# A change to a kernel

A Trainium2 kernel in raw Bass. Each change is traced through the code before it is run; then its result is given, and at the end why.

## The inputs

The reference program's inputs, by name, type and shape:

~~~text
x: float32 [8, 256, 256]
ctx_1024: float32 [8, 120, 256]
L0_xattn_Wq: float32 [256, 512]
L0_xattn_Wkv: float32 [256, 1024]
L0_xattn_null_kv: float32 [2, 64]
L0_xattn_ln_q_g: float32 [512]
L0_xattn_ln_q_b: float32 [512]
L0_xattn_ln_out_g: float32 [512]
L0_xattn_ln_out_b: float32 [512]
L0_xattn_Wout: float32 [512, 256]
L0_ffn_norm_weight: float32 [256]
L0_ffn_router_w: float32 [8, 256]
L0_ffn_router_b: float32 [8]
L0_ffn_fc1_w: float32 [8, 1024, 256]
L0_ffn_fc1_b: float32 [8, 1024]
L0_ffn_fc2_w: float32 [8, 256, 1024]
L0_ffn_fc2_b: float32 [8, 256]
~~~

## The kernel

This version passes the check below. Parts that the changes do not touch are left out, as marked.

~~~python
from contextlib import ExitStack
import concourse.bass as bass
from concourse import mybir
ALU = mybir.AluOpType
ACT = mybir.ActivationFunctionType
AX = mybir.AxisListType
F32 = mybir.dt.float32
F32R = mybir.dt.float32r
BF16 = mybir.dt.bfloat16
I32 = mybir.dt.int32
U32 = mybir.dt.uint32
P = 128
EPS = 1e-5
TOP_BIT = 30
FAR = 999.0
def steps(eng, n, stages, between=None):
    lag = max(l for l, _ in stages)
    head = lag + 2
    pairs = (n - max(0, *(-l for l, _ in stages)) - head) // 2
    def step(i):
        for l, stage in stages:
            if 0 <= i - l < n:
                stage(i - l, (i - l) % 2, (i - l) // 2)
    for i in range(head):
        step(i)
    if between:
        between()
    if pairs > 1:
        with eng.Fori(0, pairs) as j:
            for h in range(2):
                for l, stage in stages:
                    first = head + h - l
                    stage(2 * j + first, first % 2, j + first // 2)
    else:
        pairs = 0
    for i in range(head + 2 * pairs, n + lag):
        step(i)
def at_least(eng, sem, value):
    if isinstance(value, int) and value <= 0:
        return
    eng.wait_ge(sem, value)
def wait_apart(eng, sem, value, passes):
    at_least(eng, sem, value)
    if not isinstance(value, int):
        eng.sem_inc(passes)
def xattn_experts(nc, a, out, xn_dram):
    NB, NX, H = 8, 256, 256
    M = a["ctxT"].shape[-1]
    M1 = M + 1
    INNER = a["wq"].shape[-1]
    HEADS, HD = 8, INNER // 8
    C = INNER // P
    KH = H // P
    T = NB * NX
    NT = T // P
    E = a["w1T"].shape[0]
    FF = a["w1T"].shape[-1]
    FC = FF // P
    CAP = T // E
    CS = CAP // P
    ET = E * NT
    assert ET == P and CS == 2
    ctx = ExitStack()
    with ctx:
        def sb(name, shape, dt=F32):
            return ctx.enter_context(nc.sbuf_tensor(name, shape, dt))
        attention = ExitStack()
        def sba(name, shape, dt=F32):
            return attention.enter_context(nc.sbuf_tensor(name, shape, dt))
        def pb(name):
            return ctx.enter_context(nc.psum_tensor(name, [P, 512], F32))
        def sem(name):
            return ctx.enter_context(nc.semaphore(name))
        def sem2(name):
            return [sem(name + "_even"), sem(name + "_odd")]
        const = sb("const", [P, 5, P])
        ident, upper, group, before, ones = (const[:, i, :] for i in range(5))
        constb = sb("constb", [P, 4, P], BF16)
        identb, upperb, groupb, beforeb = (constb[:, i, :] for i in range(4))
        slots = sb("slots", [P, CAP])
        slotsb = sb("slotsb", [P, CAP], BF16)
        tokid = sb("tokid", [P, ET, 2])
        go = sb("go", [P, C])
        bo = sb("bo", [P, C])
        bout = sb("bout", [P, H])
        nw = sb("nw", [P, KH])
        rw = sb("rw", [P, KH, E])
        rb = sb("rb", [P, E])
        b1 = sb("b1", [P, E, FC])
        b2 = sb("b2", [P, E, H])
        nullk = sb("nullk", [P, C])
        nnullk = sb("nnullk", [P, C])
        mhalf = sb("mhalf", [P, 2])
        stat1 = sb("stat1", [P, 2, 6])
        mv1 = sb("mv1", [P, 2, 2])
        var1 = sb("var1", [P, 2, 1])
        r1 = sb("r1", [P, 2, 1])
        nm1 = sb("nm1", [P, 2, 1])
        x1 = sb("x1", [P, 2, H])
        xn = sb("xn", [P, 2, H])
        logit = sb("logit", [P, E, NT])
        lmax = sb("lmax", [P, NT])
        lsum = sb("lsum", [P, NT])
        lrec = sb("lrec", [P, NT])
        prob = sb("prob", [P, E, NT])
        probT = sb("probT", [P, P])
        hits = sb("hits", [P, 3, P], BF16)
        count = sb("count", [P, 3])
        passed = sb("passed", [P, 3])
        digit = sb("digit", [P, 1])
        digiti = sb("digiti", [P, 1], I32)
        weight = sb("weight", [P, 3])
        trial = sb("trial", [P, 2, 4], I32)
        more = sb("more", [P, TOP_BIT // 2, 4], I32)
        mask = sb("mask", [P, 2, P], BF16)
        maskT = sb("maskT", [P, 2, P], BF16)
        rows = sb("rows", [P, 2])
        rowsb = sb("rowsb", [P, 2, P], BF16)
        slotg = sb("slotg", [P, P])
        slote = sb("slote", [P, P])
        slot = sb("slot", [P, P])
        gate = sb("gate", [P, E, NT])
        gsum = sb("gsum", [P, NT])
        grec = sb("grec", [P, NT])
        gres = sb("gres", [P, ET])
        list5 = sb("list5", [P, ET, 5], BF16)
        ghm = sb("ghm", [P, 2, CS])
        ge = sb("ge", [P, 2, CS])
        listed = sb("listed", [P, 2, CS, 5])
        idx = sb("idx", [P, 2, CS], I32)
        w1 = sb("w1", [P, KH, FF])
        w2 = sb("w2", [P, FC, H])
        w1_hi = sb("w1_hi", [P, 2, KH, FF], F32R)
        w1_lo = sb("w1_lo", [P, 2, KH, FF], F32R)
        w2_hi = sb("w2_hi", [P, 2, FC, H], F32R)
        w2_lo = sb("w2_lo", [P, 2, FC, H], F32R)
        wk = sba("wk", [P, KH, INNER])
        wv = sba("wv", [P, KH, INNER])
        wq = sba("wq", [P, KH, INNER])
        wo = sba("wo", [P, C, H])
        bow = sba("bow", [P, C, P])
        gq = sba("gq", [P, INNER])
        bq = sba("bq", [P, INNER])
        wqsum = sba("wqsum", [P, KH])
        wqmean = sba("wqmean", [P, KH])
        cT = sba("cT", [P, 2, KH, M])
        nkmax0 = sba("nkmax0", [P, 2, C])
        nkmax = sba("nkmax", [P, 2, C])
        nulld = sba("nulld", [P, 2, C])
        kexp = sba("kexp", [P, 2, C, M1])
        ksum = sba("ksum", [P, 2, C])
        krec = sba("krec", [P, 2, C])
        keT = sba("keT", [M1, INNER])
        vs = sba("vs", [M1, 2, INNER])
        kv = sba("kv", [P, NB, C, P])
        xT = sba("xT", [P, 2, KH, P])
        xs = sba("xs", [P, 2, H])
        xr = sba("xr", [P, 2, H])
        statx = sba("statx", [P, 2, 6])
        squares = sba("squares", [P, 2, INNER], BF16)
        sumsq = sba("sumsq", [P, 2, 1])
        stato = sba("stato", [P, 2, 6])
        mvx = sba("mvx", [P, 2, 2])
        mvo = sba("mvo", [P, 2, 2])
        epsx = sba("epsx", [P, 2, 1])
        varq = sba("varq", [P, 2, 1])
        varo = sba("varo", [P, 2, 1])
        rq = sba("rq", [P, 2, 1])
        ro = sba("ro", [P, 2, 1])
        zq = sba("zq", [P, 2, INNER])
        nqmax = sba("nqmax", [P, 2, HEADS])
        qsum = sba("qsum", [P, 2, HEADS])
        qrec = sba("qrec", [P, 2, HEADS])
        qT = sba("qT", [P, INNER])
        os_ = sba("os", [P, 2, INNER])
        oT = sba("oT", [P, INNER])
        xnT = sba("xnT", [P, H])
        attention.close()
        onehot = sb("onehot", [P, NT, CAP], BF16)
        xe = sb("xe", [P, 2, CS, H])
        xeT_hi = sb("xeT_hi", [P, KH, CAP], F32R)
        xeT_lo = sb("xeT_lo", [P, KH, CAP], F32R)
        hm = sb("hm", [P, FC, CAP])
        hm_hi = sb("hm_hi", [P, FC, CAP], F32R)
        hm_lo = sb("hm_lo", [P, FC, CAP], F32R)
        yb = sb("yb", [P, 2, CS, H])
        ys = sb("ys", [P, 2, CS, H])
        bank = [pb(f"bank{i}") for i in range(8)]
        s_in = sem("s_in")
# ... lines 190 to 243 left out
        s_rank = sem("s_rank")
        s_sel = sem("s_sel")
        s_oh = sem("s_oh")
        s_il = sem("s_il")
        s_idx = sem("s_idx")
# ... lines 249 to 251 left out
        s_w1 = sem("s_w1")
        s_w2 = sem("s_w2")
        s_w1h = sem("s_w1h")
        s_w2h = sem("s_w2h")
        s_w1l = sem("s_w1l")
        s_w2l = sem("s_w2l")
# ... lines 258 to 260 left out
        s_hml = sem("s_hml")
        s_y = sem("s_y")
        s_yb = sem("s_yb")
        s_ys = sem("s_ys")
        s_sc = sem2("s_sc")
        s_pass_dve, s_pass_pool, s_pass_sp = sem("s_pass_dve"), sem("s_pass_pool"), sem("s_pass_sp")
        G = FC // 2
        def quarter(w, p, j):
            w = w[:] if p is None else w[:, p]
            rows, cols = w.shape[1], w.shape[2]
            if rows == KH:
                return w[:, j // 2, (j % 2) * (cols // 2):(j % 2 + 1) * (cols // 2)]
            return w[:, 2 * j:2 * j + 2, :]
        def bcast(ap, n):
            return ap.rearrange("(a n) -> a n", a=1).to_broadcast([P, n])
        PREP_BIAS = 1 + C
        PREP_GAIN = PREP_BIAS + 3 * KH + 1 + C
        PREP_DONE = PREP_GAIN + 1 + C + KH
        CONSTS = 8
        SM_PROB = 5
        ROUNDS = TOP_BIT // 2
        masks = bank[4][:, :].bitcast(BF16)
        SEL_RANKS, SEL_DONE = 2, 14
        def bit_counted(k):
            return 2 + 6 * k + 3
        BIT_MASKS = bit_counted(ROUNDS - 1) + 5
        early = ((wk[:], a["wk"]), (nullk[:], a["nullk"]), (wv[:], a["wv"]), (const[:], a["const"]))
# ... lines 288 to 294 left out
        def _(sp):
            def ctx_load(b, p, r):
                wait_apart(sp, s_v, b - 1, s_pass_sp)
                sp.dma_start(cT[:, p], a["ctxT"][b]).then_inc(s_ctx[p], 16)
            def w_load(e, p, r):
                wait_apart(sp, s_w1l, 4 * e, s_pass_sp)
                sp.dma_start(w1[:], a["w1T"][e]).then_inc(s_w1, 16)
                wait_apart(sp, s_w2l, 4 * e, s_pass_sp)
                sp.dma_start(w2[:], a["w2T"][e]).then_inc(s_w2, 16)
            def x_load(t, p, r):
                wait_apart(sp, s_eps, 3 * (t - 1), s_pass_sp)
                wait_apart(sp, s_q, t - 1, s_pass_sp)
                sp.dma_start(xT[:, p], a["xT"][r][:, :, p * P:(p + 1) * P]).then_inc(s_x[p], 16)
                sp.dma_start(xs[:, p], a["x"][r][p * P:(p + 1) * P, :]).then_inc(s_x[p], 16)
            ctx_load(0, 0, 0)
            for dst, src in early:
                sp.dma_start(dst, src).then_inc(s_in, 16)
            for p in range(2):
                sp.dma_start(vs[M:M1, p, :], a["nullv"]).then_inc(s_null, 16)
            ctx_load(1, 1, 0)
            for dst, src in middle:
                sp.dma_start(dst, src).then_inc(s_mid, 16)
            for t in range(2):
                x_load(t, t, 0)
            for dst, src in late:
                sp.dma_start(dst, src).then_inc(s_late, 16)
            w_load(0, 0, 0)
            steps(sp, NB - 2, [(0, lambda b, p, r: ctx_load(b + 2, p, r + 1))])
            def xr_load(t, p, r):
                wait_apart(sp, s_x1, t - 1, s_pass_sp)
                sp.dma_start(xr[:, p], a["x"][r][p * P:(p + 1) * P, :]).then_inc(s_xr[p], 16)
            def x_store(t, p, r):
                sp.wait_ge(s_x1, t + 1)
                sp.dma_start(out[r][p * P:(p + 1) * P, :], x1[:, p]).then_inc(s_xst[p], 16)
                sp.wait_ge(s_xn, t + 1)
                sp.dma_start(xn_dram[r][p * P:(p + 1) * P, :], xn[:, p]).then_inc(s_xst[p], 16)
            steps(sp, NT, [(0, lambda t, p, r: None if isinstance(t, int) and t < 2 else x_load(t, p, r)),
                           (3, xr_load), (6, x_store)])
            steps(sp, E - 1, [(0, lambda e, p, r: w_load(e + 1, 1 - p, r + p))])
        @block.tensor
        def _(pe):
            K, V, TK, CKV = bank[0], bank[1], bank[2], bank[3]
            mean_q, mean_o, bias_o = bank[4], bank[5], bank[6]
            def k_and_v(b, p, r):
                pe.wait_ge(s_ctx[p], 16 * (r + 1))
                at_least(pe, s_kexp, b)
                for c in range(C):
                    for k in range(KH):
                        mm = pe.matmul(K[:, c * M:(c + 1) * M], wk[:, k, c * P:(c + 1) * P], cT[:, p, k, :],
                                       start=(k == 0), stop=(k == KH - 1))
                mm.then_inc(s_k, 1)
                at_least(pe, s_vs, b)
                for k in range(KH):
                    mm = pe.matmul(V[0:M, :], cT[:, p, k, :], wv[:, k, :], start=(k == 0), stop=(k == KH - 1))
                mm.then_inc(s_v, 1)
            def k_turn(b, p, r):
                pe.wait_ge(s_kexp, b + 1)
                at_least(pe, s_keTs, b)
                for c in range(C):
                    mm = pe.transpose(TK[0:M1, c * P:(c + 1) * P], kexp[:, p, c, :], ident)
                mm.then_inc(s_keT, 1)
            def k_times_v(b, p, r):
                pe.wait_ge(s_keTs, b + 1)
                pe.wait_ge(s_vs, b + 1)
                at_least(pe, s_kv, b)
                for c in range(C):
                    mm = pe.matmul(CKV[:, c * P:(c + 1) * P], keT[:, c * P:(c + 1) * P],
                                   vs[:, p, c * P:(c + 1) * P], start=True, stop=True)
                mm.then_inc(s_ctxkv, 1)
# ... lines 364 to 379 left out
            Q, O = bank[0:2], bank[2:4]
            TQ, TO, W, X = bank[4:8]
            def queries(t, p, r):
                pe.wait_ge(s_x[p], 32 * (r + 1))
                at_least(pe, s_u, t - 1)
                for k in range(KH):
                    mm = pe.matmul(Q[p][:, :], xT[:, p, k, :], wq[:, k, :], start=(k == 0), stop=(k == KH - 1))
                mm.then_inc(s_q, 1)
            def q_turn(t, p, r):
                pe.wait_ge(s_qe, t + 1)
                at_least(pe, s_qTs, t)
                for c in range(C):
                    mm = pe.transpose(TQ[:, c * P:(c + 1) * P], zq[:, p, c * P:(c + 1) * P], ident)
                mm.then_inc(s_qT, 1)
            def attend(t, p, r):
                pe.wait_ge(s_qTs, t + 1)
                if isinstance(t, int) and t < 2:
                    pe.wait_ge(s_kv, NB)
                at_least(pe, s_os, t - 1)
                for c in range(C):
                    mm = pe.matmul(O[p][:, c * P:(c + 1) * P], qT[:, c * P:(c + 1) * P], kv[:, r, c, :],
                                   start=True, stop=True)
                mm.then_inc(s_o, 1)
            def o_turn(t, p, r):
                pe.wait_ge(s_os, t + 1)
                at_least(pe, s_oTs, t)
                for c in range(C):
                    mm = pe.transpose(TO[:, c * P:(c + 1) * P], os_[:, p, c * P:(c + 1) * P], ident)
                mm.then_inc(s_oT, 1)
            def project(t, p, r):
                pe.wait_ge(s_oTs, t + 1)
                at_least(pe, s_x1, t)
                for c in range(C):
                    mm = pe.matmul(W[:, 0:H], oT[:, c * P:(c + 1) * P], wo[:, c, :],
                                   start=(c == 0), stop=(c == C - 1))
                mm.then_inc(s_w, 1)
            def xn_turn(t, p, r):
                pe.wait_ge(s_xn, t + 1)
                at_least(pe, s_logit, t)
                for k in range(KH):
                    mm = pe.transpose(X[:, k * P:(k + 1) * P], xn[:, p, k * P:(k + 1) * P], ident)
                mm.then_inc(s_xnT, 1)
            def route(t, p, r):
                pe.wait_ge(s_xnTs, t + 1)
                for k in range(KH):
                    mm = pe.matmul(X[:, H:H + E], xnT[:, k * P:(k + 1) * P], rw[:, k, :],
                                   start=(k == 0), stop=(k == KH - 1))
                mm.then_inc(s_lg, 1)
            pe.wait_ge(s_kexp, NB)
            pe.wait_ge(s_vs, NB)
            pe.wait_ge(s_prep, PREP_DONE)
            steps(pe, NT, [(5, xn_turn), (2, q_turn), (3, o_turn), (0, queries), (2, attend), (3, project),
                           (5, route)])
            SEL = bank[0]
            pe.wait_ge(s_sm, SM_PROB)
            pe.transpose(SEL[:, 0:P], prob[:].rearrange("p e t -> p (e t)"), ident).then_inc(s_pT, 1)
            for k in range(ROUNDS):
                pe.wait_ge(s_bit, bit_counted(k))
                pe.matmul(bank[1][:, 0:3], group, count[:], start=True, stop=True).then_inc(s_cnt, 1)
            pe.wait_ge(s_bit, BIT_MASKS)
            for m in range(2):
                mm = pe.transpose(masks[:, m * P:(m + 1) * P], mask[:, m, :], identb)
            mm.then_inc(s_mT, 1)
            pe.wait_ge(s_sel, SEL_RANKS)
            pe.matmul(bank[2][:, 0:P], upperb, maskT[:, 0, :], start=True, stop=False)
            pe.matmul(bank[2][:, 0:P], rowsb[:, 0, :], beforeb, start=False, stop=True).then_inc(s_rank, 1)
            pe.matmul(bank[3][:, 0:P], upperb, maskT[:, 1, :], start=True, stop=False)
            pe.matmul(bank[3][:, 0:P], rowsb[:, 1, :], beforeb, start=False, stop=False)
            pe.matmul(bank[3][:, 0:P], rowsb[:, 0, :], groupb, start=False, stop=True).then_inc(s_rank, 1)
            LIST, XE = bank[0], bank[1]
            HB, Y = bank[2:6], bank[6:8]
            def lists(e, p, r):
                pe.wait_ge(s_oh, e + 1)
                at_least(pe, s_idx, 4 * e)
                for s in range(CS):
                    for t in range(NT):
                        mm = pe.matmul(LIST[:, 5 * s:5 * s + 5], onehot[:, t, s * P:(s + 1) * P],
                                       list5[:, e * NT + t, :],
                                       start=(t == 0), stop=(t == NT - 1))
                mm.then_inc(s_il, 1)
            def xe_turn(e, p, r):
                pe.wait_ge(s_xe[p], 32 * (r + 1))
                at_least(pe, s_xes, 2 * KH * e)
                for s in range(CS):
                    for k in range(KH):
                        mm = pe.transpose(XE[:, k * CAP + s * P:k * CAP + (s + 1) * P],
                                          xe[:, p, s, k * P:(k + 1) * P], ident)
                mm.then_inc(s_xeT, 1)
            def first(e, p, r):
                pe.wait_ge(s_xes, 2 * KH * (e + 1))
                pe.wait_ge(s_w1l, 4 * (e + 1))
                for g in range(G):
                    at_least(pe, s_hm, G * e + g - 3)
                    for f in range(2 * g, 2 * g + 2):
                        into = HB[g % 4][:, (f % 2) * CAP:(f % 2 + 1) * CAP]
                        col = slice(f * P, (f + 1) * P)
                        for k in range(KH):
                            pe.matmul(into, w1_hi[:, p, k, col], xeT_lo[:, k, :], start=(k == 0), stop=False)
                            pe.matmul(into, w1_hi[:, p, k, col], xeT_hi[:, k, :], start=False, stop=False)
                            mm = pe.matmul(into, w1_lo[:, p, k, col], xeT_hi[:, k, :], start=False,
                                           stop=(k == KH - 1))
                    mm.then_inc(s_h, 1)
            def second(s, e, p):
                at_least(pe, s_yb, CS * e + s - 1)
                for f in range(FC):
                    if s == 0 and f == 0:
                        pe.wait_ge(s_w2l, 4 * (e + 1))
                    if s == 0 and f % 2 == 0:
                        pe.wait_ge(s_hml, G * e + f // 2 + 1)
                    col = slice(s * P, (s + 1) * P)
                    pe.matmul(Y[s][:, 0:H], hm_hi[:, f, col], w2_lo[:, p, f, :], start=(f == 0), stop=False)
                    pe.matmul(Y[s][:, 0:H], hm_hi[:, f, col], w2_hi[:, p, f, :], start=False, stop=False)
                    mm = pe.matmul(Y[s][:, 0:H], hm_lo[:, f, col], w2_hi[:, p, f, :], start=False,
                                   stop=(f == FC - 1))
                mm.then_inc(s_y, 1)
            pe.wait_ge(s_sel, SEL_DONE)
            steps(pe, E, [(0, lists), (1, first), (1, lambda e, p, r: second(0, e, p)), (0, xe_turn),
                          (1, lambda e, p, r: second(1, e, p))])
        @block.vector
        def _(dve):
            K, CKV = bank[0], bank[3]
            mean_q, mean_o, bias_o = bank[4], bank[5], bank[6]
            dve.wait_ge(s_in, 16 * len(early))
            dve.tensor_scalar(nnullk[:], nullk[:], -1.0, None, ALU.mult).then_inc(s_prep, 1)
            dve.wait_ge(s_prep, 1)
            def weights():
                dve.wait_ge(s_mid, 16 * len(middle))
                for c in range(C):
                    dve.tensor_scalar(bow[:, c, :], ones, bo[:, c:c + 1], float(H), ALU.mult, ALU.mult)\
                       .then_inc(s_prep, 1)
# ... lines 510 to 517 left out
                dve.wait_ge(s_prep, PREP_BIAS + 2 * KH)
                dve.tensor_scalar(wqmean[:], wqsum[:], 1.0 / INNER, None, ALU.mult).then_inc(s_prep, 1)
                dve.wait_ge(s_prep, PREP_BIAS + 2 * KH + 1)
                for k in range(KH):
                    dve.tensor_scalar(wq[:, k, :], wq[:, k, :], wqmean[:, k:k + 1], None, ALU.subtract)\
                       .then_inc(s_prep, 1)
                dve.wait_ge(s_mean, 2)
                for c in range(C):
                    dve.tensor_scalar(wo[:, c, :], wo[:, c, :], go[:, c:c + 1], None, ALU.mult)\
                       .then_inc(s_prep, 1)
                dve.tensor_copy(bout[:], bias_o[:, 0:H]).then_inc(s_prep, 1)
                for k in range(KH):
                    dve.tensor_scalar(rw[:, k, :], rw[:, k, :], nw[:, k:k + 1], None, ALU.mult)\
                       .then_inc(s_prep, 1)
                dve.wait_ge(s_mean, 3)
# ... lines 533 to 536 left out
            def k_max(b, p, r):
                dve.wait_ge(s_k, b + 1)
                at_least(dve, s_kexp, b - 1)
                dve.tensor_reduce(nkmax0[:, p, :], K[:, 0:C * M].rearrange("q (c m) -> q c m", c=C), AX.X,
                                  ALU.max, negate=True).then_inc(s_kneg, 1)
                dve.wait_ge(s_kneg, 3 * b + 1)
                dve.tensor_tensor(nkmax[:, p, :], nkmax0[:, p, :], nnullk[:], ALU.min).then_inc(s_kneg, 1)
                dve.wait_ge(s_kneg, 3 * b + 2)
                dve.tensor_tensor(nulld[:, p, :], nkmax[:, p, :], nullk[:], ALU.add).then_inc(s_kneg, 1)
            def kv_scale(b, p, r):
                if isinstance(b, int) and b == 0:
                    dve.wait_ge(s_const, CONSTS)
                dve.wait_ge(s_kexp, b + 1)
# ... lines 550 to 563 left out
            Q, O = bank[0:2], bank[2:4]
            W, X = bank[6:8]
            heads = "q (h d) -> q h d"
            def x_stats(t, p, r):
                dve.wait_ge(s_x[p], 32 * (r + 1))
                dve.bn_stats(statx[:, p, :], xs[:, p, :]).then_inc(s_eps, 1)
                wait_apart(dve, s_eps, 3 * t + 1, s_pass_dve)
                dve.bn_aggr(mvx[:, p, :], statx[:, p, :]).then_inc(s_eps, 1)
                dve.wait_ge(s_eps, 3 * t + 2)
                dve.tensor_scalar(epsx[:, p, :], mvx[:, p, 1:2], EPS, EPS, ALU.add, ALU.mult).then_inc(s_eps, 1)
            def q_var(t, p, r):
                dve.wait_ge(s_sq, t + 1)
                dve.wait_ge(s_eps, 3 * t + 3)
                at_least(dve, s_rq, t - 1)
                dve.scalar_tensor_tensor(out=varq[:, p, :], in0=sumsq[:, p, :], scalar=1.0 / INNER,
                                         in1=epsx[:, p, :], op0=ALU.mult, op1=ALU.add).then_inc(s_var, 1)
            def q_norm(t, p, r):
                dve.wait_ge(s_rq, t + 1)
                at_least(dve, s_qT, t - 1)
                dve.scalar_tensor_tensor(out=zq[:, p, :], in0=Q[p][:, :], scalar=rq[:, p, :], in1=gq[:],
                                         op0=ALU.mult, op1=ALU.mult).then_inc(s_u, 1)
            def q_max(t, p, r):
                dve.wait_ge(s_zb, t + 1)
                at_least(dve, s_qe, t - 1)
                dve.tensor_reduce(nqmax[:, p, :], zq[:, p, :].rearrange(heads, d=HD), AX.X, ALU.max, negate=True)\
                   .then_inc(s_qmax, 1)
            def q_rec(t, p, r):
                dve.wait_ge(s_qe, t + 1)
                dve.reciprocal(qrec[:, p, :], qsum[:, p, :]).then_inc(s_qrec, 1)
            def o_scale(t, p, r):
# ... lines 594 to 604 left out
                dve.wait_ge(s_ostat, 3 * t + 2)
                dve.tensor_scalar(varo[:, p, :], mvo[:, p, 1:2], EPS, None, ALU.add).then_inc(s_ostat, 1)
            def residual(t, p, r):
                dve.wait_ge(s_w, t + 1)
# ... lines 609 to 622 left out
            def take_logits(t, p, r):
                dve.wait_ge(s_lg, t + 1)
                dve.tensor_tensor(logit[:, :, t], X[:, H:H + E],
                                  rb[:], ALU.add).then_inc(s_logit, 1)
            dve.wait_ge(s_late, 16 * len(late))
            dve.wait_ge(s_prep, PREP_DONE)
            steps(dve, NT, [(1, q_norm), (4, residual), (1, q_max), (0, x_stats), (0, q_var), (2, q_rec),
                            (2, o_scale), (5, take_logits)])
            by_tile = "q e t -> q t e"
            dve.wait_ge(s_logit, NT)
            dve.tensor_reduce(lmax[:], logit[:].rearrange(by_tile), AX.X, ALU.max).then_inc(s_sm, 1)
            dve.wait_ge(s_sm, 1)
            dve.tensor_tensor(logit[:], logit[:], lmax[:].unsqueeze(1).to_broadcast([P, E, NT]), ALU.subtract)\
               .then_inc(s_sm, 1)
            dve.wait_ge(s_lexp, 1)
# ... lines 638 to 640 left out
            dve.wait_ge(s_sm, 4)
            dve.tensor_tensor(prob[:], prob[:], lrec[:].unsqueeze(1).to_broadcast([P, E, NT]), ALU.mult)\
               .then_inc(s_sm, 1)
            dve.wait_ge(s_pT, 1)
            dve.tensor_copy(probT[:], bank[0][:, 0:P]).then_inc(s_bit, 1)
            dve.tensor_copy(trial[:, 0, :], more[:, 0, :]).then_inc(s_bit, 1)
            for k in range(ROUNDS):
# ... lines 648 to 654 left out
                                  accum_out=digit[:]).then_inc(s_bit, 1)
                dve.wait_ge(s_bit, bit_counted(k) + 1)
                dve.tensor_scalar(digiti[:], digit[:], float(1 << (TOP_BIT - 2 - 2 * k)), None, ALU.mult)\
                   .then_inc(s_bit, 1)
                dve.wait_ge(s_bit, bit_counted(k) + 2)
                step_bits = more[:, min(k + 1, TOP_BIT // 2 - 1), :]
                dve.scalar_tensor_tensor(out=nxt, in0=step_bits, scalar=digiti[:], in1=now[:, 0:1].to_broadcast([P, 4]),
                                         op0=ALU.bitwise_or, op1=ALU.bitwise_or).then_inc(s_bit, 1)
            threshold = trial[:, (TOP_BIT // 2) % 2, 0:1].bitcast(F32)
            dve.wait_ge(s_bit, bit_counted(ROUNDS - 1) + 3)
            dve.tensor_scalar(mask[:, 0, :], probT[:], threshold, 0.0, ALU.is_gt, ALU.add,
                              accum_out=rows[:, 0:1]).then_inc(s_bit, 1)
            dve.tensor_scalar(mask[:, 1, :], probT[:], threshold, 0.0, ALU.is_equal, ALU.add,
                              accum_out=rows[:, 1:2]).then_inc(s_bit, 1)
            dve.wait_ge(s_bit, BIT_MASKS)
            dve.tensor_copy(rowsb[:], rows[:].unsqueeze(2).to_broadcast([P, 2, P])).then_inc(s_sel, 1)
            dve.wait_ge(s_mT, 1)
            dve.tensor_copy(maskT[:], masks[:, 0:2 * P].rearrange("q (m n) -> q m n", m=2)).then_inc(s_sel, 1)
            dve.wait_ge(s_sel, 2)
            dve.wait_ge(s_rank, 2)
            dve.scalar_tensor_tensor(out=slotg[:], in0=bank[2][:, 0:P], scalar=-FAR, in1=maskT[:, 0, :],
                                     op0=ALU.add, op1=ALU.mult).then_inc(s_sel, 1)
            dve.scalar_tensor_tensor(out=slote[:], in0=bank[3][:, 0:P], scalar=-FAR, in1=maskT[:, 1, :],
                                     op0=ALU.add, op1=ALU.mult).then_inc(s_sel, 1)
            dve.wait_ge(s_sel, 4)
            dve.scalar_tensor_tensor(out=slot[:], in0=slotg[:], scalar=FAR, in1=slote[:],
                                     op0=ALU.add, op1=ALU.add).then_inc(s_sel, 1)
            dve.wait_ge(s_sel, 5)
            flat = gate[:].rearrange("q e t -> q (e t)")
            dve.scalar_tensor_tensor(out=flat, in0=slot[:], scalar=CAP - 0.5,
                                     in1=prob[:].rearrange("q e t -> q (e t)"),
                                     op0=ALU.is_lt, op1=ALU.mult).then_inc(s_sel, 1)
            dve.wait_ge(s_sel, 6)
            dve.tensor_reduce(gsum[:], gate[:].rearrange(by_tile), AX.X, ALU.add).then_inc(s_sel, 1)
            dve.wait_ge(s_sel, 7)
            dve.tensor_scalar(gsum[:], gsum[:], 1e-9, None, ALU.max).then_inc(s_sel, 1)
            dve.wait_ge(s_sel, 8)
            dve.reciprocal(grec[:], gsum[:]).then_inc(s_sel, 1)
            dve.wait_ge(s_sel, 9)
            dve.tensor_tensor(gate[:], gate[:], grec[:].unsqueeze(1).to_broadcast([P, E, NT]), ALU.mult)\
               .then_inc(s_sel, 1)
            dve.wait_ge(s_sel, 10)
            dve.tensor_copy(list5[:, :, 2], flat).then_inc(s_sel, 1)
            dve.wait_ge(s_sel, 11)
            dve.tensor_tensor(gres[:], flat, list5[:, :, 2], ALU.subtract).then_inc(s_sel, 1)
            dve.wait_ge(s_sel, 12)
            dve.tensor_copy(list5[:, :, 3], gres[:]).then_inc(s_sel, 1)
            dve.wait_ge(s_sel, 13)
            dve.tensor_tensor(list5[:, :, 4], gres[:], list5[:, :, 3], ALU.subtract).then_inc(s_sel, 1)
            LIST, XE, Y = bank[0], bank[1], bank[6:8]
            def one_hots(e, tiles):
                at_least(dve, s_il, e)
                for t in tiles:
                    ins = dve.tensor_scalar(onehot[:, t, :], slotsb[:], slot[:, bass.ds(e * NT + t, 1)], None,
                                            ALU.is_equal)
                if t == NT - 1:
                    ins.then_inc(s_oh, 1)
            def take_lists(e, p, r):
                dve.wait_ge(s_il, e + 1)
                at_least(dve, s_sc[p], 32 * r)
                dve.tensor_copy(listed[:, p, :, :], LIST[:, 0:5 * CS].rearrange("q (s f) -> q s f", f=5))\
                   .then_inc(s_idx, 1)
                dve.wait_ge(s_idx, 4 * e + 1)
                dve.tensor_tensor(idx[:, p, :], listed[:, p, :, 0], listed[:, p, :, 1], ALU.add).then_inc(s_idx, 1)
                dve.tensor_tensor(ghm[:, p, :], listed[:, p, :, 2], listed[:, p, :, 3], ALU.add).then_inc(s_idx, 1)
                dve.wait_ge(s_idx, 4 * e + 3)
                dve.tensor_tensor(ge[:, p, :], ghm[:, p, :], listed[:, p, :, 4], ALU.add).then_inc(s_idx, 1)
            def split_xe(e, p, r):
                dve.wait_ge(s_xeT, e + 1)
                at_least(dve, s_h, G * e)
                for k in range(KH):
                    dve.tensor_scalar(xeT_hi[:, k, :], XE[:, k * CAP:(k + 1) * CAP], nw[:, k:k + 1], None,
                                      ALU.mult).then_inc(s_xes, 1)
                for k in range(KH):
                    dve.wait_ge(s_xes, 2 * KH * e + k + 1)
                    dve.scalar_tensor_tensor(out=xeT_lo[:, k, :], in0=XE[:, k * CAP:(k + 1) * CAP],
                                             scalar=nw[:, k:k + 1], in1=xeT_hi[:, k, :].bitcast(F32),
                                             op0=ALU.mult, op1=ALU.subtract).then_inc(s_xes, 1)
            def split_hm(e, g):
                dve.wait_ge(s_hmh, G * e + g + 1)
                dve.tensor_tensor(hm_lo[:, 2 * g:2 * g + 2, :], hm[:, 2 * g:2 * g + 2, :],
                                  hm_hi[:, 2 * g:2 * g + 2, :].bitcast(F32), ALU.subtract).then_inc(s_hml, 1)
            def w1_low(e, p, r):
                if isinstance(e, int) and e < 2:
                    return
                for j in range(4):
                    dve.wait_ge(s_w1h, 4 * e + j + 1)
                    dve.tensor_tensor(quarter(w1_lo, p, j), quarter(w1, None, j),
                                      quarter(w1_hi, p, j).bitcast(F32), ALU.subtract).then_inc(s_w1l, 1)
            def add_bias(s, e, p):
                dve.wait_ge(s_y, CS * e + s + 1)
                if s == 0:
                    at_least(dve, s_ys, CS * (e - 1))
                dve.tensor_tensor(yb[:, p, s, :], Y[s][:, 0:H], b2[:, e, :], ALU.add).then_inc(s_yb, 1)
            stages = [(0, take_lists)]
            for g in range(G):
                stages += [(1, lambda e, p, r, g=g: split_hm(e, g)),
                           (-1, lambda e, p, r, g=g: one_hots(e, range(2 * g, 2 * g + 2)))]
            stages += [(1, lambda e, p, r: add_bias(0, e, p)), (-1, lambda e, p, r: one_hots(e, range(2 * G, 3 * G))),
                       (0, split_xe), (-1, lambda e, p, r: one_hots(e, range(3 * G, NT))),
                       (1, lambda e, p, r: add_bias(1, e, p)), (-1, w1_low)]
            one_hots(0, range(NT))
            steps(dve, E, stages)
        @block.scalar
        def _(act):
            K, V, TK = bank[0], bank[1], bank[2]
            def k_exp(b, p, r):
                act.wait_ge(s_kneg, 3 * (b + 1))
                at_least(act, s_keT, b - 1)
                at_least(act, s_ksum, 2 * (b - 1))
                for c in range(C):
                    act.activation(kexp[:, p, c, 0:M], K[:, c * M:(c + 1) * M], ACT.Exp,
                                   bias=nkmax[:, p, c:c + 1], accum_out=ksum[:, p, c:c + 1])
                act.activation(kexp[:, p, :, M], nulld[:, p, :], ACT.Exp).then_inc(s_kexp, 1)
            def v_copy(b, p, r):
                act.wait_ge(s_v, b + 1)
                at_least(act, s_ctxkv, b - 1)
                act.activation(vs[0:M, p, :], V[0:M, :], ACT.Copy).then_inc(s_vs, 1)
            def keT_copy(b, p, r):
                act.wait_ge(s_keT, b + 1)
                at_least(act, s_ctxkv, b)
                act.activation(keT[:], TK[0:M1, :], ACT.Copy).then_inc(s_keTs, 1)
            act.wait_ge(s_null, 32)
            steps(act, NB, [(1, keT_copy), (0, k_exp), (0, v_copy)])
            Q = bank[0:2]
            TQ, TO, W, X = bank[4:8]
            def q_squares(t, p, r):
                act.wait_ge(s_q, t + 1)
                at_least(act, s_var, t - 1)
                act.activation(squares[:, p, :], Q[p][:, :], ACT.Square, accum_out=sumsq[:, p, :]).then_inc(s_sq, 1)
            def q_exp(t, p, r):
                act.wait_ge(s_qmax, t + 1)
                at_least(act, s_qrec, t - 1)
                for h in range(HEADS):
                    part = zq[:, p, h * HD:(h + 1) * HD]
                    ins = act.activation(part, part, ACT.Exp, bias=nqmax[:, p, h:h + 1],
                                         accum_out=qsum[:, p, h:h + 1])
                ins.then_inc(s_qe, 1)
            def qT_copy(t, p, r):
                act.wait_ge(s_qT, t + 1)
                at_least(act, s_o, t)
                act.activation(qT[:], TQ[:, :], ACT.Copy).then_inc(s_qTs, 1)
            def oT_copy(t, p, r):
                act.wait_ge(s_oT, t + 1)
                at_least(act, s_w, t)
                act.activation(oT[:], TO[:, :], ACT.Copy).then_inc(s_oTs, 1)
            def xn_scale(t, p, r):
                act.wait_ge(s_r1, 2 * (t + 1))
                act.wait_ge(s_x1, t + 1)
                at_least(act, s_xnT, t - 1)
                at_least(act, s_xst[p], 32 * r)
                act.activation(xn[:, p, :], x1[:, p, :], ACT.Identity, bias=nm1[:, p, :], scale=r1[:, p, :]).then_inc(s_xn, 1)
            def xnT_copy(t, p, r):
                act.wait_ge(s_xnT, t + 1)
                at_least(act, s_lg, t)
                act.activation(xnT[:], X[:, 0:H], ACT.Copy).then_inc(s_xnTs, 1)
            steps(act, NT, [(5, xnT_copy), (2, qT_copy), (3, oT_copy), (4, xn_scale), (0, q_squares),
                            (1, q_exp)])
            act.wait_ge(s_sm, 2)
            act.activation(prob[:], logit[:], ACT.Exp).then_inc(s_lexp, 1)
            def w1_high(e, p, r):
                for j in range(4):
                    if j == 0:
                        act.wait_ge(s_w1, 16 * (e + 1))
                        at_least(act, s_h, G * (e - 1))
                    act.activation(quarter(w1_hi, p, j), quarter(w1, None, j), ACT.Copy).then_inc(s_w1h, 1)
            def w2_high(e, p, j):
                if j == 0:
                    act.wait_ge(s_w2, 16 * (e + 1))
                    at_least(act, s_y, CS * (e - 1))
                act.activation(quarter(w2_hi, p, j), quarter(w2, None, j), ACT.Copy).then_inc(s_w2h, 1)
            for e in range(2):
                w1_high(e, e, 0)
                for j in range(4):
                    w2_high(e, e, j)
            HB = bank[2:6]
            def gelu(e, g):
                act.wait_ge(s_h, G * e + g + 1)
                at_least(act, s_hml, G * (e - 1) + g + 1)
                for f in range(2 * g, 2 * g + 2):
                    ins = act.activation(hm[:, f, :], HB[g % 4][:, (f % 2) * CAP:(f % 2 + 1) * CAP], ACT.Gelu,
                                         bias=b1[:, bass.ds(e, 1), f])
                ins.then_inc(s_hm, 1)
            def hm_high(e, g):
                act.wait_ge(s_hm, G * e + g + 1)
                if g == 0:
                    at_least(act, s_y, CS * e)
                act.activation(hm_hi[:, 2 * g:2 * g + 2, :], hm[:, 2 * g:2 * g + 2, :], ACT.Copy)\
                   .then_inc(s_hmh, 1)
            def weigh(e, p, r):
                for s in range(CS):
                    act.wait_ge(s_yb, CS * e + s + 1)
                    if s == 0:
                        at_least(act, s_sc[p], 32 * r)
                    act.activation(ys[:, p, s, :], yb[:, p, s, :], ACT.Copy, scale=ge[:, p, s:s + 1])\
                       .then_inc(s_ys, 1)
            stages = []
            for g in range(G):
                stages += [(1, lambda e, p, r, g=g: gelu(e, g)),
                           (0, lambda e, p, r, g=g: None if isinstance(e, int) and e < 2 else w2_high(e, p, g)),
                           (1, lambda e, p, r, g=g: hm_high(e, g))]
            stages += [(-1, lambda e, p, r: None if isinstance(e, int) and e < 2 else w1_high(e, p, r)), (1, weigh)]
            steps(act, E, stages)
        @block.gpsimd
        def _(pool):
            pool.memset(mhalf[:], -0.5).then_inc(s_const, 1)
            pool.memset(kv[:], 0.0).then_inc(s_const, 1)
            pool.wait_ge(s_in, 16 * len(early))
            for i in range(4):
                pool.tensor_copy(constb[:, i, :], const[:, i, :]).then_inc(s_const, 1)
            pool.wait_ge(s_mid, 16 * len(middle))
            pool.tensor_copy(slotsb[:], slots[:]).then_inc(s_const, 1)
            pool.tensor_copy(list5[:, :, 0:2], tokid[:]).then_inc(s_const, 1)
            def q_root(t, p, r):
                pool.wait_ge(s_var, t + 1)
                at_least(pool, s_u, t - 1)
                pool.tensor_tensor(rq[:, p, :], varq[:, p, :], mhalf[:, 0:1], ALU.pow).then_inc(s_rq, 1)
            def q_bias(t, p, r):
                pool.wait_ge(s_u, t + 1)
                pool.tensor_tensor(zq[:, p, :], zq[:, p, :], bq[:], ALU.add).then_inc(s_zb, 1)
            def o_root(t, p, r):
                pool.wait_ge(s_ostat, 3 * (t + 1))
                at_least(pool, s_x1, t - 1)
                pool.tensor_tensor(ro[:, p, :], varo[:, p, :], mhalf[:, 0:1], ALU.pow).then_inc(s_ro, 1)
            def x_bias(t, p, r):
                pool.wait_ge(s_xr[p], 16 * (r + 1))
                pool.tensor_tensor(xr[:, p, :], xr[:, p, :], bout[:], ALU.add).then_inc(s_xb, 1)
            def x1_root(t, p, r):
                pool.wait_ge(s_x1stat, 3 * (t + 1))
                at_least(pool, s_xn, t - 1)
                pool.tensor_tensor(r1[:, p, :], var1[:, p, :], mhalf[:, 0:1], ALU.pow).then_inc(s_r1, 1)
                wait_apart(pool, s_r1, 2 * t + 1, s_pass_pool)
                pool.tensor_scalar(nm1[:, p, :], mv1[:, p, 0:1], r1[:, p, :], -1.0, ALU.mult, ALU.mult)\
                    .then_inc(s_r1, 1)
            pool.wait_ge(s_late, 16 * len(late))
            pool.wait_ge(s_const, CONSTS)
            pool.wait_ge(s_prep, PREP_DONE)
            steps(pool, NT, [(1, q_bias), (4, x1_root), (3, x_bias), (0, q_root), (2, o_root)])
            xn_rows = xn_dram.rearrange("b n h -> (b n) h")
            out_rows = out.rearrange("b n h -> (b n) h")
            def gather(e, p, r):
                at_least(pool, s_xeT, e - 1)
                wait_apart(pool, s_idx, 4 * (e + 1), s_pass_pool)
                for s in range(CS):
                    pool.indirect_dma_start(
                        xe[:, p, s, :], None, xn_rows,
                        bass.IndirectOffsetOnAxis(ap=idx[:, p, s:s + 1].bitcast(U32), axis=0)).then_inc(s_xe[p], 16)
            def scatter(e, p, r):
                if p == 0:
                    at_least(pool, s_sc[1], 32 * r)
                else:
                    pool.wait_ge(s_sc[0], 32 * (r + 1))
                wait_apart(pool, s_ys, CS * (e + 1), s_pass_pool)
                for s in range(CS):
                    pool.indirect_dma_start(
                        out_rows, bass.IndirectOffsetOnAxis(ap=idx[:, p, s:s + 1].bitcast(U32), axis=0),
                        ys[:, p, s, :], None, compute_op=ALU.add).then_inc(s_sc[p], 16)
            def w1_low(e, p, j):
                pool.wait_ge(s_w1h, 4 * e + j + 1)
                pool.tensor_tensor(quarter(w1_lo, p, j), quarter(w1, None, j), quarter(w1_hi, p, j).bitcast(F32),
                                   ALU.subtract).then_inc(s_w1l, 1)
            def w2_low(e, p, r):
                for j in range(4):
                    pool.wait_ge(s_w2h, 4 * e + j + 1)
                    pool.tensor_tensor(quarter(w2_lo, p, j), quarter(w2, None, j),
                                       quarter(w2_hi, p, j).bitcast(F32), ALU.subtract).then_inc(s_w2l, 1)
            for e in range(2):
                for j in range(4):
                    w1_low(e, e, j)
                w2_low(e, e, 0)
            for p in range(2):
                pool.wait_ge(s_xst[p], 32 * (NT // 2))
            steps(pool, E, [(2, scatter), (0, gather),
                            (0, lambda e, p, r: None if isinstance(e, int) and e < 2 else w2_low(e, p, r))])
            for p in range(2):
                pool.wait_ge(s_sc[p], 32 * (E // 2))
def build(nc, args, out):
    xn_dram = nc.dram_tensor("xn_rows", (8, 256, 256), F32, kind="Internal").ap()
    xattn_experts(nc, args, out, xn_dram)
def kernel(**inputs):
# ... lines 935 to 940 left out
    tile_of, expert_of = part % 16, part // 16
    same = expert_of[:, None] == expert_of[None, :]
    const = _np.stack([_np.eye(128), part[:, None] < part[None, :], same,
                       same & (tile_of[:, None] < tile_of[None, :]), _np.full((128, 128), 1 / 256)], 1)
    tokid = _np.stack([_np.broadcast_to(part[:, None], (128, 128)),
                       _np.broadcast_to(128 * tile_of[None, :], (128, 128))], 2)
    more = _np.array([[j << (28 - 2 * k) for j in range(4)] for k in range(15)], _np.int32).reshape(-1)
    wkv = i["L0_xattn_Wkv"]
    def rows(w):
        return w.reshape(-1, 128, w.shape[-1]).transpose(1, 0, 2)
    named = {
        "x": i["x"],
# ... lines 953 to 957 left out
        "nullk": _np.tile(i["L0_xattn_null_kv"][0], 2)[:, None].repeat(4, 1),
        "nullv": _np.tile(i["L0_xattn_null_kv"][1], 8)[None, :],
# ... lines 960 to 978 left out
    for name, value in named.items():
        value = _np.ascontiguousarray(value)
        arrays[f"in_{name}_dram"] = value
        args[name] = nc.dram_tensor(f"in_{name}_dram", value.shape, _mybir.dt.from_np(value.dtype),
                                    kind="ExternalInput").ap()
    out = nc.dram_tensor("out_0_dram", (8, 256, 256), F32, kind="ExternalOutput").ap()
    build(nc, args, out)
    r = _run(nc, [arrays], core_ids=[0])
    return r.results[0]["out_0_dram"]
~~~

## The check

Each version is built for the chip and then run in the instruction-level simulator with its race detector on. The run must end, and the outputs must be finite and agree with the reference within bounds. A version can fail by a data race, a semaphore race, a deadlock, NaN or inf, wrong values, a read of memory that it has not written, or a refusal by the build. The simulator fills memory that was never written with NaN and refuses most reads of bytes that still belong to an earlier tile.

## Change 1, to the kernel above

~~~diff
--- before.py
+++ after.py
@@ -126,6 +126,7 @@
         list5 = sb("list5", [P, ET, 5], BF16)
         ghm = sb("ghm", [P, 2, CS])
         ge = sb("ge", [P, 2, CS])
+        fields = sb("fields", [P, NT, 5], BF16)
         listed = sb("listed", [P, 2, CS, 5])
         idx = sb("idx", [P, 2, CS], I32)
         w1 = sb("w1", [P, KH, FF])
@@ -449,12 +450,12 @@
             LIST, XE = bank[0], bank[1]
             HB, Y = bank[2:6], bank[6:8]
             def lists(e, p, r):
-                pe.wait_ge(s_oh, e + 1)
+                pe.wait_ge(s_oh, 2 * (e + 1))
                 at_least(pe, s_idx, 4 * e)
                 for s in range(CS):
                     for t in range(NT):
                         mm = pe.matmul(LIST[:, 5 * s:5 * s + 5], onehot[:, t, s * P:(s + 1) * P],
-                                       list5[:, e * NT + t, :],
+                                       fields[:, t, :],
                                        start=(t == 0), stop=(t == NT - 1))
                 mm.then_inc(s_il, 1)
             def xe_turn(e, p, r):
@@ -704,6 +705,8 @@
             LIST, XE, Y = bank[0], bank[1], bank[6:8]
             def one_hots(e, tiles):
                 at_least(dve, s_il, e)
+                if 0 in tiles:
+                    dve.tensor_copy(fields[:], list5[:, bass.ds(e * NT, NT), :]).then_inc(s_oh, 1)
                 for t in tiles:
                     ins = dve.tensor_scalar(onehot[:, t, :], slotsb[:], slot[:, bass.ds(e * NT + t, 1)], None,
                                             ALU.is_equal)
@@ -753,6 +756,7 @@
             stages += [(1, lambda e, p, r: add_bias(0, e, p)), (-1, lambda e, p, r: one_hots(e, range(2 * G, 3 * G))),
                        (0, split_xe), (-1, lambda e, p, r: one_hots(e, range(3 * G, NT))),
                        (1, lambda e, p, r: add_bias(1, e, p)), (-1, w1_low)]
+            dve.wait_ge(s_sel, SEL_DONE)
             one_hots(0, range(NT))
             steps(dve, E, stages)
         @block.scalar
@@ -818,15 +822,15 @@
                         act.wait_ge(s_w1, 16 * (e + 1))
                         at_least(act, s_h, G * (e - 1))
                     act.activation(quarter(w1_hi, p, j), quarter(w1, None, j), ACT.Copy).then_inc(s_w1h, 1)
-            def w2_high(e, p, j):
-                if j == 0:
-                    act.wait_ge(s_w2, 16 * (e + 1))
-                    at_least(act, s_y, CS * (e - 1))
-                act.activation(quarter(w2_hi, p, j), quarter(w2, None, j), ACT.Copy).then_inc(s_w2h, 1)
+            def w2_high(e, p, r):
+                for j in range(4):
+                    if j == 0:
+                        act.wait_ge(s_w2, 16 * (e + 1))
+                        at_least(act, s_y, CS * (e - 1))
+                    act.activation(quarter(w2_hi, p, j), quarter(w2, None, j), ACT.Copy).then_inc(s_w2h, 1)
             for e in range(2):
                 w1_high(e, e, 0)
-                for j in range(4):
-                    w2_high(e, e, j)
+                w2_high(e, e, 0)
             HB = bank[2:6]
             def gelu(e, g):
                 act.wait_ge(s_h, G * e + g + 1)
@@ -848,12 +852,12 @@
                         at_least(act, s_sc[p], 32 * r)
                     act.activation(ys[:, p, s, :], yb[:, p, s, :], ACT.Copy, scale=ge[:, p, s:s + 1])\
                        .then_inc(s_ys, 1)
-            stages = []
-            for g in range(G):
-                stages += [(1, lambda e, p, r, g=g: gelu(e, g)),
-                           (0, lambda e, p, r, g=g: None if isinstance(e, int) and e < 2 else w2_high(e, p, g)),
-                           (1, lambda e, p, r, g=g: hm_high(e, g))]
-            stages += [(-1, lambda e, p, r: None if isinstance(e, int) and e < 2 else w1_high(e, p, r)), (1, weigh)]
+            def later(split):
+                return lambda e, p, r: None if isinstance(e, int) and e < 2 else split(e, p, r)
+            stages = [(1, lambda e, p, r: gelu(e, 0))]
+            for g in range(1, G):
+                stages += [(1, lambda e, p, r, g=g: gelu(e, g)), (1, lambda e, p, r, g=g: hm_high(e, g - 1))]
+            stages += [(1, lambda e, p, r: hm_high(e, G - 1)), (0, later(w2_high)), (-1, later(w1_high)), (1, weigh)]
             steps(act, E, stages)
         @block.gpsimd
         def _(pool):
~~~

### Trace

1. Hunks in order.
 - New SBUF tensor `fields` [P, NT, 5] BF16: 16·5·2 = 160 bytes per partition, one copy.
 - `lists`: the wait becomes `2 * (e + 1)` on `s_oh`, and the moving operand becomes `fields[:, t, :]`.
 - `one_hots`: when tile 0 is in `tiles`, a DVE copy of 16 rows of `list5` into `fields`, incrementing `s_oh`.
 - DVE gains `wait_ge(s_sel, SEL_DONE)` before `one_hots(0, range(NT))`.
 - `w2_high` does all four quarters in one call; the prologue call is adjusted.
 - ACT stages: `hm_high(e, g-1)` now follows `gelu(e, g)`; all of `w2_high` moves behind the last `hm_high`, before `w1_high` and `weigh`.

2. Constants. ET = E·NT = 128 and NT = 8·256/128 = 16, so E = 8. `quarter` takes two rows of w2 per j for four j, and the stage list called j = g over G, so FC = 8 and G = 4. The `one_hots` parts are ranges 0–1, 2–3, 4–5, 6–7, 8–11 and 12–15. Only the first holds 0 and only the last holds 15. Each expert therefore raises `s_oh` exactly twice.

3. Does the PE see both increments of its own expert? For e=0, the copy makes 1 and tile 15 makes 2; `lists(0)` waits 2. For e=1, DVE first waits `s_il` ≥ 1, which only `lists(0)` gives, so no increment of expert 1 can arrive before `lists(0)` has passed its wait. For e=4, the wait is 10, with 8 from experts 0–3. For e=7, it is 16, the final total. All increments come from one engine, and the wait needs every one so far, so no other mix of increments can meet it. The remaining one-hots before tile 15 rest on DVE completion order as the `s_oh` increment on tile 15 did; the new copy carries its own increment, so its landing is counted itself.

4. Can `fields` be overwritten while the PE reads it? There is one buffer. The copy for e stands after `at_least(dve, s_il, e)`. `s_il` is raised by the last matmul of `lists(e-1)`, and the Trainium skill (TensorE page) states that matmuls start and complete in program order. So all 32 reads are over. For e=0 nothing has read it. Two successive copies are ordered through the same chain.

5. Who writes `list5` before the first copy? Columns 0:2 come from Pool, the eighth increment of `s_const`: two memsets, four constb copies, slotsb, list5, which equals `CONSTS = 8`. DVE waits for it in `kv_scale` under `b == 0` by `dve.wait_ge(s_const, CONSTS)`; the call is left out, but that function also provides the kv that later stages use, and the printed wait precedes its work. Columns 2, 3, 4 come from DVE at `s_sel` increments 11, 13 and 14. The count: rowsb 1, maskT 2, slotg 3, slote 4, slot 5, gate 6, gsum 7 and 8, grec 9, gate 10, column 2 11, gres 12, column 3 13, column 4 14. The VectorE page warns that a same-engine read after write is not safe without a semaphore; `dve.wait_ge(s_sel, SEL_DONE)`, 14, is exactly that wait and covers the last column. `list5` is not written afterwards.

6. Operand legality. Source is `list5[:, bass.ds(e * NT, NT), :]`: at e=7 it covers rows 112..127, inside ET = 128. Shapes are [P,16,5] on both sides, bf16 in SBUF. A register offset on that dimension of a DVE input is already the form of `slot[:, bass.ds(e * NT + t, 1)]`, here with 16 rows instead of one. Matmul operands remain bf16 with bf16, each row starting at 10·t bytes, a multiple of two. Growth is 160 bytes, so no space sum is made.

7. Can the new ACT order break `hm` or `hm_hi`? For expert e the order is gelu0, gelu1, high0, gelu2, high1, gelu3, high2, high3. `hm_high(e,g)` waits `s_hm` ≥ 4e+g+1; the count may already include g+1, but gelu g has finished by then because ACT is FIFO and the increments rise in order. `gelu(e,g)` waits `s_hml` ≥ 4(e-1)+g+1, so `split_hm(e-1,g)` has read the old `hm`, itself after `hm_high(e-1,g)`. `hm_hi` is rewritten only after `hm_high(e,0)` passes `s_y` ≥ 2e, and the later groups follow it on ACT. The order holds.

8. Does gelu1 before high0 lock up? `gelu(e,1)` needs `s_h` 4e+2. `first(e)` at g=1 asks `s_hm` ≥ 4e-2, and at g=3 asks ≥ 4e, all gelus of expert e-1. None needs a `hm_high` of expert e. `second(0,e)` waits `s_hml` only after `first`. `hm_high(e,0)` needs both `second(.,e-1)`, which the PE issues in the step before `first(e)`. No cycle.

9. Does the later `w2_high` lock up? ACT step i: gelu and high of i-1, `w2_high(i)`, `w1_high(i+1)`, `weigh(i-1)`. Take i=2, the first live one: it waits `s_w2` ≥ 48 and `s_y` ≥ 2. The load waits `s_w2l` ≥ 8, given by Pool's prologue; `s_y` 2 comes from `second(.,0)` in PE step 1, whose hm_lo follows ACT step 1. Then `w1_high(3)` waits `s_w1` ≥ 64; SP issues that after w2(2) and after `s_w1l` ≥ 12, which is DVE `w1_low(2)` in step 1, fed by `w1_high(2)` in ACT step 1. At i=5: load w2(5) needs `s_w2l` 20, Pool `w2_low(4)`, after `gather(4)` and `scatter(2)`; `scatter(2)` needs `weigh(2)` in ACT step 3. All point back. At i=7 `w1_high(8)` is outside the range, and `second(.,7)` in PE step 8 gets w2l from Pool step 7.

10. Is `w2_hi[p]` still free when written? `s_y` ≥ 2(e-1) stands in quarter 0 and the others follow on ACT. It means `second` of e-2 is complete, hence also `w2_low(e-2)`. `w2_lo` follows `s_w2h`. The raw `w2` is reloaded only after Pool's four increments, each after the ACT read of its quarter. Prologue order is w1(0), w2(0), w1(1), w2(1) as before; `later` skips e<2 there, and in the loop e starts at 3.

11. Can `steps` shift anything? The largest lag stays 1 and the least -1, so head = 3 and pairs = (8-1-3)//2 = 2 on ACT and DVE, and each stage visits the e it had, each once and with the parity it had. DVE step 0 runs `one_hots(1)` after `take_lists(0)`, which already waited `s_il` 1, so the extra copy adds no new dependence.

12. Weighing. No fault followed. The riskiest new access is the single-buffered `fields`: its rewrite is closed by `at_least(dve, s_il, e)`, its source by `wait_ge(s_sel, SEL_DONE)`, its reader by `2 * (e + 1)`. The remaining doubt is the register-offset copy and the unseen lines. The forecast is a pass.

Verdict before the run: it passes the check (chance of passing: 90 in 100).

### Result

The version passed the check.

## Why change 1 passed

A near version failed with a data race:

~~~text
RaceCondition: Single-core race (core 0)
READ(list5) without proper synchronization with prior op WRITE(list5) which is DVE instruction #448, but this READ is only synchronized with DVE instructions through #447.
Prior Instruction I-2845 : DVE TensorTensor wait:S[s_sel]>=13 out=[dt.bfloat16@list5_set+4:[[640, 128], [5, 128]]] in=[dt.float32@gres_set:[[128, 128], [1, 128]], dt.bfloat16@list5_set+3:[[640, 128], [5, 128]]] op=AluOpType.subtract  update:S[s_sel]++1
Current Instruction I-2846 : DVE TensorCopy out=[dt.bfloat16@fields_set:[[80, 128], [1, 80]]] in=[dt.bfloat16@list5_set:[[640, 128], [1, 80]]]  update:S[s_oh]++1
~~~

From that version to this one:

~~~diff
--- before.py
+++ after.py
@@ -757,4 +757,5 @@
                        (0, split_xe), (-1, lambda e, p, r: one_hots(e, range(3 * G, NT))),
                        (1, lambda e, p, r: add_bias(1, e, p)), (-1, w1_low)]
+            dve.wait_ge(s_sel, SEL_DONE)
             one_hots(0, range(NT))
             steps(dve, E, stages)
~~~

The change adds a DVE read of `list5` right behind the DVE write of its last column. `dve.tensor_copy(fields[:], list5[:, bass.ds(e * NT, NT), :])` follows the subtract into `list5[:, :, 4]`, whose increment brings `s_sel` to 14. `dve.wait_ge(s_sel, SEL_DONE)` stands between them. It runs once, before expert 0, and covers every later copy because nothing writes `list5` afterwards.

The near version lacks that one line. Its message names the pair: I-2845, which waits `s_sel` ≥ 13 and writes at `list5_set+4`, and I-2846, which reads 80 elements, 16 rows of 5, as the first copy does. The read was synchronized only through DVE #447, while the write is #448.

In the original kernel DVE did not read `list5` after that write. The reader was the PE, behind `pe.wait_ge(s_sel, SEL_DONE)`. That wait still stands, but cannot order the first DVE read.

The deciding rule, from the message and the Trainium skill's VectorE page, is that program order on DVE does not make a read after a write safe. Reuse of the single `fields` is held by `at_least(dve, s_il, e)`, and its reader by `pe.wait_ge(s_oh, 2 * (e + 1))`.

The trace in hindsight. The forecast was right. Step 5 decided it: it counted `s_sel` to 14 and named the added wait as the guard of the last column, which is the pair that the near run reports. Steps 3, 4, 8, 9 and 10 recount correctly, including `s_oh` 2, 10 and 16 and `s_w2l` 8 and 20.

Step 3 leaned on DVE completion order for the one-hots before tile 15, with the old code as its support; step 5 rested partly on the left-out call of `kv_scale`. The pass settles for the checker the doubts about the register-offset copy and those unseen lines. Nothing was run on a chip.

To carry over. When a change moves a read onto the engine that writes the buffer, check for a wait or an explicit drain on that engine covering the last write; the former reader's wait on another engine does not serve by itself.
